# A change to a kernel

A Trainium2 kernel in Tile. Each change is traced through the code before it is run; then its result is given, and at the end why.

## The reference

~~~python
import numpy as np
import jax
import jax.numpy as jnp
def _softmax(x, axis=-1):
    return jax.nn.softmax(x, axis=axis)
def _gelu(x):
    return jax.nn.gelu(x, approximate=True)
def _silu(x):
    return jax.nn.silu(x)
def _sigmoid(x):
    return jax.nn.sigmoid(x)
def _layernorm(x, axis=-1, eps=1e-5):
    m = jnp.mean(x, axis=axis, keepdims=True)
    v = jnp.var(x, axis=axis, keepdims=True)
    return (x - m) / jnp.sqrt(v + eps)
def _scatter_add(tgt, idx, src, axis=0):
    return tgt.at[idx].add(src)
def _segment_sum(src, seg, n):
    return jax.ops.segment_sum(src, seg, n)
kernel_name = 'mk_adj_resnorm_d2_adj_128_096363'
def setup_inputs(seed: int = 0):
    np.random.seed(seed)
    _w = jnp.asarray
    def _rec_inputs():
        import jax
        import jax.numpy as jnp
        _gk = jax.random.key(seed)
        x = -6.503e-05 + 0.07158 * jax.random.normal(jax.random.fold_in(_gk, 1), (2708, 128), jnp.float32)
        _w = (1.0 + jnp.arange(2708, dtype=jnp.float32)) ** -0.5
        _w = _w / _w.mean()
        _pij = jnp.clip(0.0014771 * _w[:, None] * _w[None, :], 0.0, 1.0)
        _a = jax.random.uniform(jax.random.fold_in(_gk, 2), (2708, 2708)) < _pij
        _a = jnp.logical_or(_a, jnp.eye(2708, dtype=bool))
        _af = _a.astype(jnp.float32)
        _af = _af / jnp.maximum(_af.sum(-1, keepdims=True), 1.0)
        adj = _af
        return x, adj
    x, adj = _rec_inputs()
    def _L0_gnn_setup():
        import jax, jax.numpy as jnp
        import numpy as np
        EPS = 1e-05
        MIN_NORM = 1e-15
        def _norm(x):
            return jnp.maximum(jnp.linalg.norm(x, axis=-1, keepdims=True), MIN_NORM)
        def _artanh(x):
            return jnp.arctanh(jnp.clip(x, -1.0 + EPS, 1.0 - EPS))
        def expmap0(u):
            un = _norm(u)
            return jnp.tanh(un) * u / un
        def logmap0(y):
            yn = _norm(y)
            return _artanh(yn) * y / yn
        def mobius_matvec(W, x):
            mx = x @ W
            xn = _norm(x)
            mxn = _norm(mx)
            res = jnp.tanh(mxn / xn * _artanh(xn)) * mx / mxn
            zero = jnp.all(mx == 0.0, axis=-1, keepdims=True)
            return jnp.where(zero, 0.0, res)
        def mobius_scalar_mul(r, x):
            xn = _norm(x)
            return jnp.tanh(r * _artanh(xn)) * x / xn
        def _clamp_abs(x, eps=1e-10):
            return jnp.where(x >= 0.0, jnp.maximum(x, eps), jnp.minimum(x, -eps))
        key = jax.random.key(seed)
        k1, k2, k3 = jax.random.split(key, 3)
        N, D_IN, D_OUT = (8192, 128, 128)
        AVG_DEG = 64.0
        v = 0.1 * jax.random.normal(k1, (N, D_IN), dtype=jnp.float32)
        X = expmap0(v)
        mask = (jax.random.uniform(k2, (N, N)) < AVG_DEG / N).astype(jnp.float32)
        mask = mask + jnp.eye(N, dtype=jnp.float32)
        A_hat = mask / mask.sum(-1, keepdims=True)
        W = jax.random.uniform(k3, (D_IN, D_OUT), dtype=jnp.float32)
        return {'X': X, 'A_hat': A_hat, 'W': W}
    _L0_gnn_all = _L0_gnn_setup()
    _L0_gnn_in = {k: v for k, v in _L0_gnn_all.items() if k in ('W', )}
    del _L0_gnn_all
    def _L1_gnn_setup():
        import jax, jax.numpy as jnp
        import numpy as np
        LN_EPS = 1e-05
        key = jax.random.key(seed)
        ks = jax.random.split(key, 6)
        N, D = (1024, 128)
        return {'node_feats': jax.random.normal(ks[0], (N, D), dtype=jnp.float32), 'adj': jax.random.uniform(ks[1], (N, N), dtype=jnp.float32), 'msg_w': jax.random.normal(ks[2], (D, 2 * D), dtype=jnp.float32) * 0.05, 'msg_b': jax.random.normal(ks[3], (D,), dtype=jnp.float32) * 0.05, 'upd_w': jax.random.normal(ks[4], (D, 2 * D), dtype=jnp.float32) * 0.05, 'upd_b': jax.random.normal(ks[5], (D,), dtype=jnp.float32) * 0.05, 'ln_w': jnp.ones((D,), dtype=jnp.float32), 'ln_b': jnp.zeros((D,), dtype=jnp.float32)}
    _L1_gnn_all = _L1_gnn_setup()
    _L1_gnn_in = {k: v for k, v in _L1_gnn_all.items() if k in ('msg_w', 'msg_b', 'upd_w', 'upd_b', 'ln_w', 'ln_b', )}
    del _L1_gnn_all
    return {
        "x": x,
        "adj": adj,
        "L0_gnn_W": _L0_gnn_in["W"],
        "L1_gnn_msg_w": _L1_gnn_in["msg_w"],
        "L1_gnn_msg_b": _L1_gnn_in["msg_b"],
        "L1_gnn_upd_w": _L1_gnn_in["upd_w"],
        "L1_gnn_upd_b": _L1_gnn_in["upd_b"],
        "L1_gnn_ln_w": _L1_gnn_in["ln_w"],
        "L1_gnn_ln_b": _L1_gnn_in["ln_b"],
    }
def reference(x, adj, L0_gnn_W, L1_gnn_msg_w, L1_gnn_msg_b, L1_gnn_upd_w, L1_gnn_upd_b, L1_gnn_ln_w, L1_gnn_ln_b):
    import jax
    import jax.numpy as jnp
    def _L0_gnn_ref(X, A_hat, W):
        import jax, jax.numpy as jnp
        import numpy as np
        EPS = 1e-05
        MIN_NORM = 1e-15
        def _norm(x):
            return jnp.maximum(jnp.linalg.norm(x, axis=-1, keepdims=True), MIN_NORM)
        def _artanh(x):
            return jnp.arctanh(jnp.clip(x, -1.0 + EPS, 1.0 - EPS))
        def expmap0(u):
            un = _norm(u)
            return jnp.tanh(un) * u / un
        def logmap0(y):
            yn = _norm(y)
            return _artanh(yn) * y / yn
        def mobius_matvec(W, x):
            mx = x @ W
            xn = _norm(x)
            mxn = _norm(mx)
            res = jnp.tanh(mxn / xn * _artanh(xn)) * mx / mxn
            zero = jnp.all(mx == 0.0, axis=-1, keepdims=True)
            return jnp.where(zero, 0.0, res)
        def mobius_scalar_mul(r, x):
            xn = _norm(x)
            return jnp.tanh(r * _artanh(xn)) * x / xn
        def _clamp_abs(x, eps=1e-10):
            return jnp.where(x >= 0.0, jnp.maximum(x, eps), jnp.minimum(x, -eps))
        XW = mobius_matvec(W, X)
        sq = jnp.sum(XW * XW, axis=-1, keepdims=True)
        gamma = 2.0 / jnp.maximum(1.0 - sq, EPS)
        nominator = A_hat @ (gamma * XW)
        denominator = _clamp_abs(A_hat @ (gamma - 1.0))
        two_mean = nominator / denominator
        m = mobius_scalar_mul(0.5, two_mean)
        r = A_hat.sum(-1, keepdims=True)
        AXW = mobius_scalar_mul(r, m)
        return expmap0(jax.nn.relu(logmap0(AXW)))
    def _L1_gnn_ref(node_feats, adj, msg_w, msg_b, upd_w, upd_b, ln_w, ln_b):
        import jax, jax.numpy as jnp
        import numpy as np
        LN_EPS = 1e-05
        D = node_feats.shape[-1]
        s = node_feats @ msg_w[:, :D].T
        d = node_feats @ msg_w[:, D:].T
        messages = jax.nn.gelu(s[:, None, :] + d[None, :, :] + msg_b, approximate=False)
        aggregated = jnp.einsum('ijd,ij->id', messages, adj)
        combined = jnp.concatenate([node_feats, aggregated], axis=-1)
        new_feats = combined @ upd_w.T + upd_b
        h = jax.nn.gelu(new_feats, approximate=False) + node_feats
        mu = jnp.mean(h, axis=-1, keepdims=True)
        var = jnp.var(h, axis=-1, keepdims=True)
        return (h - mu) / jnp.sqrt(var + LN_EPS) * ln_w + ln_b
    x = _layernorm(x + _L0_gnn_ref(x, adj, L0_gnn_W), axis=-1)
    x = _layernorm(x + _L1_gnn_ref(x, adj, L1_gnn_msg_w, L1_gnn_msg_b, L1_gnn_upd_w, L1_gnn_upd_b, L1_gnn_ln_w, L1_gnn_ln_b), axis=-1)
    return x
~~~

## The kernel

This version passes the check below. Parts that the changes do not touch are left out, as marked.

~~~python
from contextlib import ExitStack
import numpy as np
import concourse.bass as bass
import concourse.tile as tile
from concourse import mybir
from concourse.masks import make_identity
from concourse._compat import with_exitstack
F32 = mybir.dt.float32
U32 = mybir.dt.uint32
BF16 = mybir.dt.bfloat16
I32 = mybir.dt.int32
AF = mybir.ActivationFunctionType
OP = mybir.AluOpType
AX = mybir.AxisListType
P = 128
BALL_EPS = 1e-5
MIN_NORM = 1e-15
DEN_EPS = 1e-10
LN_EPS = 1e-5
MAGIC = 1597463007.0
FAR = 6.103033
BREAKS = (11, 18)
CHUNKS = [(0, 16), (16, 22)]
GROUPS = [(0, 8), (8, 6), (14, 4), (18, 2), (20, 2)]
EARLY = 8
SPLIT = 16
RING = 7
def group_of(b):
    if b == 0:
        return [
            [(0, 1, 8), (1, 2, 8)],
            [(2, 4, 8), (4, 6, 4), (6, 8, 4)],
            [(8, 10, 4), (10, 12, 4), (12, 14, 4), (14, 16, 4)],
            [(16, 19, 4), (19, 22, 4)],
        ]
    s = [4, 2, 2, 1] if b == 1 else [2, 1, 1, 1] if b < 9 else [1] * 4
    return [[(0, 4, s[0]), (4, 8, s[1]), (8, 16, s[2]), (16, 22, s[3])]]
TILES = [6, 6, 5, 3, 8, 7, 5, 5, 4, 4, 4, 4, 4, 3, 3, 4, 3, 3, 3, 3, 3, 3, 3, 2, 1]
LATE = [0, 0, 0, 3, 2, 3, 2, 2, 1, 1, 2, 2, 2, 1, 1, 2, 1, 1, 2, 1, 2, 2, 2, 1, 1]
SPAN = 8192.0
def lists():
    out, t, c = [], 0, 0
    for b in range(22):
        for groups in group_of(b):
            n, late = TILES[len(out)], LATE[len(out)]
            wa = 8 * sum(g[2] for g in groups if g[0] < SPLIT)
            wb = 8 * sum(g[2] for g in groups if g[0] >= SPLIT)
            wa, wb = wa + 8 * (wa > 0), wb + 8 * (wb > 0)
            out.append((b, groups, c, wa, wb, t, n, late))
            t += n
            c += wa + wb
    return out, t, c
# ... lines 53 to 63 left out
):
    nc = tc.nc
    N, D = adj.shape[0], P
    assert N % 2 == 0
    NB = (N + P - 1) // P
    NP = NB * P
    rows = [min(P, N - b * P) for b in range(NB)]
    full = NB if rows[-1] == P else NB - 1
    LISTS, NT, NC = lists()
    CMAX = max(v[3] + v[4] for v in LISTS)
    NL = len(LISTS)
    TMAX = max(TILES)
    const = ctx.enter_context(tc.tile_pool(name="const", bufs=1))
    big = ctx.enter_context(tc.tile_pool(name="big", bufs=1))
    sc = ctx.enter_context(tc.tile_pool(name="sc", bufs=1))
    ps = ctx.enter_context(tc.tile_pool(name="ps", bufs=2, space=bass.MemoryType.PSUM))
    pk = const.tile([P, pack.shape[1]], F32, name="pk")
    nc.scalar.dma_start(pk, pack)
    w0_sb, wT, rowvec, o = pk[:, :D], pk[:, D : 5 * D].rearrange("p (i d) -> p i d", d=D), {}, 5 * D
    for name in ("ub", "lw", "lb", "mbr"):
        rowvec[name] = pk[:, o : o + D]
        o += D
    mb, dg = pk[:, o : o + 1], pk[:, o + 1 : o + 1 + NB]
    xT = big.tile([P, NP], F32, name="xT")
    x_sb = big.tile([P, NB, D], F32, name="x_sb")
    for q, (to, of) in enumerate(((xT, x_t), (x_sb.rearrange("p b d -> p (b d)"), x_nm))):
# ... lines 90 to 92 left out
    ident = const.tile([P, P], F32, name="ident")
    make_identity(nc, ident)
    ones = const.tile([P, P], F32, name="ones")
    nc.gpsimd.memset(ones, 1.0)
    nhalf = const.tile([P, 1], F32, name="nhalf")
    nc.gpsimd.memset(nhalf, -0.5)
    ones_b = const.tile([P, P], BF16, name="ones_b")
    nc.gpsimd.memset(ones_b, 1.0)
    tri = const.tile([P, P], BF16, name="tri")
    nc.gpsimd.affine_select(
        tri, ones_b, pattern=[[1, P]], compare_op=OP.is_gt, fill=0.0, base=0, channel_multiplier=-1
    )
    loose = dict(allow_small_or_imprecise_dtypes=True)
    iota = const.tile([P, TMAX * P], F32, name="iota")
    nc.gpsimd.iota(iota, pattern=[[1, TMAX * P]], base=0, channel_multiplier=0, **loose)
    iotaN = const.tile([P, P], F32, name="iotaN")
    nc.gpsimd.tensor_scalar(iotaN, iota[:, :P], float(N), 1.0, op0=OP.mult, op1=OP.add)
    nc.gpsimd.tensor_scalar_add(iota, iota, 0.5)
    place = const.tile([P, TMAX], F32, name="place")
    nc.gpsimd.iota(place, pattern=[[P, TMAX]], base=1, channel_multiplier=1, **loose)
    nc.gpsimd.tensor_scalar(place, place, SPAN, float(SPLIT * P), op0=OP.mult, op1=OP.add)
    zs = []
    for i in range(2):
        z = const.tile([P, CMAX + 1], F32, name=f"z{i}")
        nc.gpsimd.iota(z[:, 0:1], pattern=[[0, 1]], base=0, channel_multiplier=1, **loose)
        nc.gpsimd.tensor_scalar(z[:, 0:1], z[:, 0:1], float(N), 1.0, op0=OP.mult, op1=OP.add)
        zs.append(z)
    key = const.tile([P, SPLIT], I32, name="key")
    nc.gpsimd.iota(key, pattern=[[-1, SPLIT]], base=127 + 23, channel_multiplier=0)
    nc.vector.tensor_scalar(key, key, 23, None, op0=OP.logical_shift_left)
    kd = const.tile([P, SPLIT, P], BF16, name="kd")
    nc.gpsimd.affine_select(
        kd,
        key.bitcast(F32).unsqueeze(2).to_broadcast([P, SPLIT, P]),
        pattern=[[0, SPLIT], [-1, P]],
        compare_op=OP.is_equal,
        fill=0.0,
        base=0,
        channel_multiplier=1,
    )
    mrow = const.tile([1, 4, P], BF16, name="mrow")
    nc.gpsimd.iota(mrow, pattern=[[0, 4], [-1, P]], base=P, channel_multiplier=0, **loose)
    R = big.tile([P, NT, P], F32, name="R")
    J = const.tile([P, NT], U32, name="J")
    V = const.tile([P, NT], F32, name="V")
    rid = const.tile([P, NT], F32, name="rid")
    top = const.tile([P, NC], F32, name="top")
    limit = const.tile([P, NT], F32, name="limit")
    nc.gpsimd.memset(limit, N - 1.0)
    for _, _, _, wa, wb, t0, n, late in LISTS:
        if n > late:
            nc.gpsimd.memset(limit[:, t0 : t0 + n - late], SPLIT * P - 1.0)
    deg = const.tile([P, NL, 3], F32, name="deg")
    nc.gpsimd.memset(deg, 0.0)
    oe = const.tile([P, NL, 2], F32, name="oe")
    signs = const.tile([P, NB], F32, name="signs")
    poss = const.tile([P, NL], F32, name="poss")
    cap = const.tile([P, NL], F32, name="cap")
    least = const.tile([P, NL], F32, name="least")
    for l, (_, _, _, wa, wb, _, n, late) in enumerate(LISTS):
        nc.gpsimd.memset(cap[:, l : l + 1], float(n * P))
        nc.gpsimd.memset(least[:, l : l + 1], float((n - late) * P if wa and wb else 0))
    of_block = {b: [l for l, v in enumerate(LISTS) if v[0] == b] for b in range(NB)}
    def gather(o, src, at):
        nc.gpsimd.indirect_dma_start(
            out=o, out_offset=None, in_=src, in_offset=bass.IndirectOffsetOnAxis(ap=at, axis=0)
        )
    mx = big.tile([P, NB, D], F32, name="mx")
    y = big.tile([P, NB, D + 2], F32, name="y")
    nom = big.tile([P, NB, D + 2], F32, name="nom")
    def bank(name, bufs=2):
        return ps.tile([P, 512], F32, name=name, bufs=bufs)
    def flat(t):
        return t.rearrange("p b d -> p (b d)")
    def wide(t, n):
        return t.unsqueeze(1).to_broadcast([P, n, D])
    count = [0]
    def cols(n):
        count[0] += 1
        return sc.tile([P, n], F32, name=f"c{count[0]}")
    def rsqrt(v, n, pool=None):
        if pool is None:
            h, t, o = cols(n).bitcast(I32), cols(n), cols(n)
        else:
            h = pool.tile([P, n], I32, name="rh")
            t = pool.tile([P, n], F32, name="rt")
            o = pool.tile([P, n], F32, name="ro")
        nc.vector.tensor_scalar(h, v.bitcast(I32), 1, None, op0=OP.arith_shift_right)
        nc.vector.tensor_scalar(o.bitcast(I32), h, -1.0, MAGIC, op0=OP.mult, op1=OP.add)
        for _ in range(3):
            nc.vector.tensor_mul(t, o, o)
            nc.vector.scalar_tensor_tensor(t, t, -0.5, v, op0=OP.mult, op1=OP.mult)
            nc.vector.scalar_tensor_tensor(o, t, 1.5, o, op0=OP.add, op1=OP.mult)
        return o
    def root(ss, n):
        a, o = cols(n), cols(n)
        nc.vector.tensor_scalar_max(a, ss, MIN_NORM * MIN_NORM)
        q = rsqrt(a, n)
        nc.vector.tensor_mul(o, a, q)
        return o, q
    def artanh(v, n):
# ... lines 194 to 207 left out
        return p
    def touch(func, after):
        nc.scalar.activation(cols(1), after[:, 0:1], func)
    stream = ctx.enter_context(tc.tile_pool(name="stream", bufs=2))
    small = ctx.enter_context(tc.tile_pool(name="small", bufs=2))
    edge = ctx.enter_context(tc.tile_pool(name="edge", bufs=2))
    fin = ctx.enter_context(tc.tile_pool(name="fin", bufs=2))
    ss_x, ss_m = cols(NB), cols(NB)
    touch(AF.Ln, ones)
    quads = [(g, min(4, NB - g)) for g in range(0, NB, 4)]
    for g, n in quads:
        mp = bank("kx")
# ... lines 220 to 222 left out
        setup = nc.scalar.copy(flat(mx[:, g : g + n, :]), mp[:, : n * P])
        t = small.tile([P, 4, D], F32, name="work", bufs=3)
        nc.vector.tensor_mul(t[:, :n, :], mx[:, g : g + n, :], mx[:, g : g + n, :])
        nc.vector.tensor_reduce(ss_m[:, g : g + n], t[:, :n, :], axis=AX.X, op=OP.add)
    for b in range(NB):
        t = small.tile([P, D], F32, name="junk")
        setup = nc.scalar.activation(t, x_sb[:, b, :], AF.Square, accum_out=ss_x[:, b : b + 1])
# ... lines 230 to 246 left out
    nc.vector.memset(y[:, :, D + 1 : D + 2], 1.0)
    nc.vector.tensor_scalar(y[:, :, D], v, 2.0, -1.0, op0=OP.mult, op1=OP.add)
    for g, n in quads:
        nc.vector.tensor_mul(
            y[:, g : g + n, :D], mx[:, g : g + n, :], c[:, g : g + n].unsqueeze(2).to_broadcast([P, n, D])
        )
    ss, ssp = cols(NB), cols(NB)
    def layer0(b):
        aT = stream.tile([P, NB, P], F32, name="aT")
        nc.sync.dma_start(aT, adj_t[b])
        sgn = stream.tile([P, NB, P], BF16, name="sgn", bufs=1)
        nc.scalar.activation(sgn, aT, AF.Sign, accum_out=signs[:, b : b + 1])
        op = bank("mp")
        for j in range(NB):
            if j in BREAKS:
                yield
            nc.tensor.matmul(
                op[:, : D + 2], lhsT=aT[:, j, :], rhs=y[:, j, :], start=(j == 0), stop=(j == NB - 1)
            )
        nc.vector.scalar_tensor_tensor(
            nom[:, b, :], y[:, b, :], dg[:, b : b + 1], op[:, : D + 2], op0=OP.mult, op1=OP.add
        )
        v, t = nom[:, b, :D], small.tile([P, D], F32, name="junk")
        nc.scalar.activation(t, v, AF.Square, accum_out=ss[:, b : b + 1])
        t = small.tile([P, D], F32, name="junk_p", bufs=1)
        nc.vector.scalar_tensor_tensor(
            t, v, 0.0, v, op0=OP.max, op1=OP.mult, accum_out=ssp[:, b : b + 1]
        )
        yield sgn
    def keys(l, sgn):
        b, groups, c0, wa, wb, *_ = LISTS[l]
        w = len(groups) * P
        kp = bank("kx")
        nc.tensor.matmul(
            kp[:, :w], lhsT=ones_b[0:1, :], rhs=mrow.rearrange("p g m -> p (g m)")[:, :w], start=True, stop=False
        )
        for i, (j0, j1, _) in enumerate(groups):
            for j in range(j0, j1):
                q = j if j0 < SPLIT else j - SPLIT + 10
                nc.tensor.matmul(
                    kp[:, i * P : (i + 1) * P], lhsT=sgn[:, j, :], rhs=kd[:, q, :], start=False,
                    stop=(i == len(groups) - 1 and j == j1 - 1),
                )
        c = c0 + 8 * (wa > 0)
        for i, (_, _, S) in enumerate(groups):
            seg = kp[:, i * P : (i + 1) * P].rearrange("p (m s) -> p s m", s=S)
            for s in range(S):
                nc.vector.max(top[:, c : c + 8], seg[:, s, :])
                c += 8
        t = small.tile([P, 4 * P], BF16, name="junk_s", bufs=1)
        nc.scalar.activation(t[:, :w], kp[:, :w], AF.Sign, accum_out=poss[:, l : l + 1])
    EXP = 0x7F800000
    def extract(l):
        b, groups, c0, wa, wb, t0, n, late = LISTS[l]
        C = wa + wb
        def tmp(name, dt=F32, w=CMAX):
            return small.tile([P, w], dt, name=name)[:, :C]
# ... lines 304 to 306 left out
        nc.vector.tensor_scalar(
            lead.bitcast(I32)[:, u0:u1], tk.bitcast(I32)[:, u0:u1], EXP, None, op0=OP.bitwise_and
        )
        nc.vector.tensor_tensor(rest[:, u0:u1], tk[:, u0:u1], lead[:, u0:u1], op=OP.subtract)
        if wa:
            nc.vector.max(tk[:, 0:8], rest[:, 8:wa])
# ... lines 313 to 315 left out
        parts = [(k, s) for k, s in ((0, slice(0, wa)), (1, slice(wa, C))) if s.stop > s.start]
# ... lines 317 to 320 left out
        whole = tmp("whole", I32)
        nc.scalar.copy(whole, tk)
        op = bank("sel", 1)
        db = small.tile([P, 3], BF16, name="db")
# ... lines 325 to 328 left out
        mid = small.tile([P, 2], F32, name="mid")
        nc.vector.scalar_tensor_tensor(mid, op[:, 0:2], -2.0, deg[:, l, 1:3], op0=OP.mult, op1=OP.subtract)
        for k, _ in parts:
            first = n - late if k and wa else 0
            dl = deg[:, l, k + 1 : k + 2]
            for k0 in range(first, n, 4):
                k1 = min(n, k0 + 4)
                r0 = small.tile([P, 4 * P], F32, name="work", bufs=3)[:, : (k1 - k0) * P]
# ... lines 337 to 343 left out
        scan, code = tmp("scan"), tmp("code")
        bits, low = tmp("bits", I32), tmp("low", I32)
        nc.vector.tensor_scalar(
            bits, tk.bitcast(I32), 16, 0x7F80, op0=OP.logical_shift_right, op1=OP.bitwise_and
        )
        nc.vector.tensor_scalar(low, whole, 255, None, op0=OP.bitwise_and)
        for k, s in parts:
            nc.vector.tensor_tensor_scan(scan[:, s], m[:, s], m[:, s], oe[:, l, k : k + 1], op0=OP.add, op1=OP.max)
            nc.vector.scalar_tensor_tensor(
                code[:, s], bits[:, s], 17281.0 + 768 * k, low[:, s], op0=OP.subtract, op1=OP.add
            )
        z = zs[l % 2][:, : C + 1]
        nc.vector.scalar_tensor_tensor(z[:, 1:], scan, SPAN, code, op0=OP.mult, op1=OP.add)
        F = small.tile([P, TMAX], U32, name="F", bufs=3)
        step = 512 // (C + 1)
        for k0 in range(0, n, step):
            k1 = min(n, k0 + step)
            w = k1 - k0
            t = slice(t0 + k0, t0 + k1)
# ... lines 363 to 365 left out
            dist = small.tile([P, 512], F32, name="work", bufs=3)[:, : w * C].rearrange("p (t c) -> p t c", t=w)
# ... lines 367 to 370 left out
            near = small.tile([P, TMAX], F32, name="near")[:, :w]
            nc.vector.tensor_reduce(near, dist, axis=AX.X, op=OP.min, apply_absolute_value=True)
            nc.vector.scalar_tensor_tensor(J[:, t], near, -1.0, limit[:, t], op0=OP.add, op1=OP.min)
            nc.vector.scalar_tensor_tensor(
                F[:, k0:k1], J[:, t], float(b * P * N - 1), rid[:, t], op0=OP.add, op1=OP.add
            )
        for t in range(t0, t0 + n):
            gather(V[:, t : t + 1], adj.rearrange("i (j o) -> (i j) o", o=1), F[:, t - t0 : t - t0 + 1])
    x1, x1T = x_sb, xT
    s_nm = mx
    def layer0_end(b0, b1):
        n = b1 - b0
        sb = slice(b0, b1)
        den, r = nom[:, sb, D], nom[:, sb, D + 1]
        di, t, v, e, f = (cols(n) for _ in range(5))
        nc.vector.tensor_scalar_max(di, den, DEN_EPS)
        nc.vector.tensor_scalar_min(t, den, -DEN_EPS)
# ... lines 388 to 407 left out
        nc.vector.tensor_mul(w, w, t)
        un, uq = root(w, n)
        nc.scalar.activation(f, un, AF.Tanh)
        nc.vector.tensor_mul(f, f, uq)
        nc.vector.tensor_mul(f, f, e)
        if b1 < NB:
            touch(AF.Ln, un)
        yield
        st, mv = sc.tile([P, n, 6], F32, name=f"st{b0}"), sc.tile([P, n, 2], F32, name=f"mv{b0}")
        parts = [(g, min(4, b1 - g)) for g in range(b0, b1, 4)]
        for g, gn in parts:
            tm = nom[:, g : g + gn, :D]
            for k in range(gn):
                nc.scalar.activation(nom[:, g + k, :D], nom[:, g + k, :D], AF.Relu, scale=f[:, g + k - b0 : g + k - b0 + 1])
            nc.vector.tensor_add(tm, tm, x_sb[:, g : g + gn, :])
            for k in range(gn):
# ... lines 424 to 429 left out
        for g, gn in parts:
# ... lines 431 to 438 left out
            dt = edge.tile([P, 4, D], F32, name="dt", bufs=1)
            for k0 in range(0, gn, 2):
                n2 = min(2, gn - k0)
                sd = bank("X")
                for k in range(n2):
                    i = slice((g + k0 + k) * P, (g + k0 + k + 1) * P)
                    nc.tensor.matmul(
                        sd[:, 2 * k * D : 2 * (k + 1) * D], lhsT=x1T[:, i], rhs=flat(wT[:, 0:2, :]), start=True, stop=True
                    )
                sd = sd.rearrange("p (b h d) -> p h b d", h=2, d=D)[:, :, :n2, :]
                last["ACT"] = nc.scalar.copy(dt[:, k0 : k0 + n2, :], sd[:, 1])
                i = slice(g + k0, g + k0 + n2)
                nc.vector.tensor_add(s_nm[:, i, :], sd[:, 0], wide(rowvec["mbr"], n2))
            nc.sync.dma_start(
                table[g * P : (g + gn) * P, :].rearrange("(b p) d -> p b d", p=P), dt[:, :gn, :]
            )
            last["DVE"] = nc.vector.tensor_add(nom[:, g : g + gn, :D], s_nm[:, g : g + gn, :], dt[:, :gn, :])
    last = {}
    ends, found, placed = [], [], []
    with tc.issue_after(setup.ins):
        for b in range(NB):
            work = layer0(b)
            next(work)
            for x in placed:
                next(x, None)
            placed = []
            next(work)
            for x in found:
                next(x)
            placed, found = found, []
            sgn = next(work)
            for l in of_block[b]:
                keys(l, sgn)
                found.append(extract(l))
            if b == 0 or b == NB - 1:
                for x in found:
                    next(x)
                    next(x, None)
                for x in placed:
                    next(x, None)
                found, placed = [], []
            for e in ends:
                next(e, None)
            for b0, b1 in CHUNKS:
                if b == b1 - 1 and b1 < NB:
                    ends.append(layer0_end(b0, b1))
                    next(ends[-1])
    for e in ends:
        for _ in e:
            pass
    with tc.high_priority():
        for _ in layer0_end(*CHUNKS[-1]):
            pass
    gd = nom
    for ins in last.values():
        ctx.enter_context(tc.issue_after(ins.ins))
    for g, n in quads:
        nc.scalar.activation(gd[:, g : g + n, :D], gd[:, g : g + n, :D], AF.Gelu)
        for k in range(n):
            nc.scalar.mul(gd[:, g + k, :D], gd[:, g + k, :D], dg[:, g + k : g + k + 1])
    xlb = y
    for g, n in quads:
        nc.vector.tensor_add(xlb[:, g : g + n, :D], x1[:, g : g + n, :], wide(rowvec["lb"], n))
    def moments(v, st, mv, ks, k0=0):
        for k in ks:
            nc.vector.bn_stats(st[:, k - k0, :], v[:, k, :])
            nc.vector.bn_aggr(mv[:, k, :], st[:, k - k0, :])
    def inverse_root(ve, n, pool, last):
        if not last:
            return rsqrt(ve, n, pool)
        o = pool.tile([P, n], F32, name="ro")
        nc.gpsimd.tensor_tensor(o, ve, nhalf[:, 0:1].to_broadcast([P, n]), op=OP.pow)
        return o
    def update(h, k, b, ags):
        up = bank("sel", 1)
        s = slice(b * P, (b + 1) * P)
        nc.tensor.matmul(up[:, :D], lhsT=x1T[:, s], rhs=wT[:, 2, :], start=True, stop=False)
        for ag in ags:
            nc.tensor.matmul(up[:, :D], lhsT=ag, rhs=wT[:, 3, :], start=False, stop=False)
        nc.tensor.matmul(up[:, :D], lhsT=ones[0:1, :], rhs=rowvec["ub"][0:1, :], start=False, stop=True)
        nc.scalar.activation(h[:, k, :], up[:, :D], AF.Gelu)
    def finish(h, b0, n, pool, last):
        mv = mvs.pop(b0)
        ve = pool.tile([P, n], F32, name="ve1")
# ... lines 523 to 525 left out
        st = pool.tile([P, n, 6], F32, name="st1")
        mw = pool.tile([P, n, 2], F32, name="mv1")
# ... lines 528 to 534 left out
        ve = pool.tile([P, n], F32, name="ve1")
# ... lines 536 to 538 left out
        if not last:
            nb = pool.tile([P, n], F32, name="nb")
# ... lines 541 to 550 left out
    def first(h, b0, n, pool, k):
        if k == 0:
            mvs[b0] = pool.tile([P, n, 2], F32, name="mv0")
        st = pool.tile([P, 1, 6], F32, name="st0")
        nc.vector.tensor_add(h[:, k, :], h[:, k, :], x1[:, b0 + k, :])
        moments(h, st, mvs[b0], [k], k)
    def node(h, k, b, b0, n, ag, more, pool):
        agT = edge.tile([P, P], F32, name="agT")
        nc.scalar.copy(agT, ag[:, :P])
        yield
        update(h, k, b, [agT, *more])
        yield
        first(h, b0, n, pool, k)
        if k == n - 1:
            yield
            yield from finish(h, b0, n, pool, last=(b == NB - 1))
    queue = []
    def step():
        for g in list(queue):
            if next(g, queue) is queue:
                queue.remove(g)
    def ring(w):
        return edge.tile([P, 4, P], F32, name="dd", bufs=RING)[:, :w, :]
    def messages(b, ag, tiles, first, final, bins, room=ring):
        for q, k0 in enumerate(range(0, len(tiles), 4)):
            ts = tiles[k0 : k0 + 4]
            w = len(ts)
            dd = room(w)
            X = bank(bins[q % len(bins)]).rearrange("p (t d) -> p t d", d=D)[:, :w, :]
            rv = edge.tile([P, 4, P], F32, name="rv", bufs=3)
            for k, t in enumerate(ts):
                gather(dd[:, k, :], table[: SPLIT * P] if t in soon else table, J[:, t : t + 1])
                nc.tensor.matmul(X[:, k, :], lhsT=R[:, t, :], rhs=s_nm[:, b, :], start=True, stop=True)
                nc.vector.tensor_scalar(
                    rv[:, k, :], iotaN, rid[:, t : t + 1], V[:, t : t + 1], op0=OP.is_equal, op1=OP.mult
                )
            nc.vector.tensor_tensor(dd, X, dd, op=OP.add)
            nc.scalar.activation(dd, dd, AF.Gelu)
            for k in range(w):
                nc.tensor.matmul(
                    ag[:, :P],
                    lhsT=dd[:, k, :],
                    rhs=rv[:, k, :],
                    start=(first and k0 == 0 and k == 0),
                    stop=(final and k0 + k == len(tiles) - 1),
                )
            step()
    def own(b, ag):
        nc.tensor.matmul(ag[:, :P], lhsT=gd[:, b, :D], rhs=ident, start=True, stop=False)
    early, late, soon = {}, {}, set()
    for b in range(NB):
        spans = [(t0, t0 + n - lt, t0 + n) for l in of_block[b] for *_, t0, n, lt in [LISTS[l]]]
        early[b] = [t for a, e, _ in spans for t in range(a, e)]
        late[b] = [t for _, e, z in spans for t in range(e, z)]
        soon.update(early[b])
    slab, quads_in = stream.tile([P, NB, P], F32, name="aT"), [0, 0]
    def roomy(w):
        quads_in[0] += 1
        if quads_in[0] <= RING:
            return ring(w)
        quads_in[1] += w
        return slab[:, quads_in[1] - w : quads_in[1], :]
    for b in range(EARLY):
        ag = bank("ag", 1)
        own(b, ag)
        messages(b, ag, early[b], False, True, ["X"], roomy)
        nc.scalar.copy(gd[:, b, :D], ag[:, :P])
    for g0, gn in GROUPS:
        h = gd[:, g0 : g0 + gn, :D]
        for b in range(g0, g0 + gn):
            ag = bank("mp")
            if b < EARLY:
                messages(b, ag, late[b], True, True, ["X", "kx"])
            else:
                own(b, ag)
                messages(b, ag, early[b] + late[b], False, True, ["X", "kx"])
            queue.append(node(h, b - g0, b, g0, gn, ag, [gd[:, b, :D]] if b < EARLY else [], fin))
    while queue:
        step()
    bad = sc.tile([P, NL], F32, name="bad")
    nc.vector.tensor_add(bad, oe[:, :, 1], deg[:, :, 2])
    nc.vector.tensor_tensor(bad, bad, cap, op=OP.is_gt)
    low_ = sc.tile([P, NL], F32, name="low_")
    nc.vector.tensor_tensor(low_, oe[:, :, 1], least, op=OP.is_lt)
    nc.vector.tensor_add(bad, bad, low_)
    runs = []
# ... lines 637 to 643 left out
        for c0, _, wa, wb, k in runs
        for s in ([slice(0, 8)] if wa else []) + ([slice(wa + wb - 8, wa + wb)] if wb else [])
    ]
    bad1 = sc.tile([P, len(seconds) + 2], F32, name="bad1")
    for i, v in enumerate(seconds):
        k = v.shape[1]
        f = small.tile([P, NL, 8], F32, name="bits3")[:, :k, :]
        nc.vector.tensor_scalar(f.bitcast(I32), v.bitcast(I32), EXP, None, op0=OP.bitwise_and)
# ... lines 652 to 658 left out
    flags = sc.tile([P, 2], F32, name="flags")
# ... lines 660 to 664 left out
    cnt = sc.tile([P, 2], F32, name="cnt")
# ... lines 666 to 670 left out
    tot = sc.tile([P, 4], F32, name="tot")
# ... lines 672 to 675 left out
    flag = sc.tile([P, 1], I32, name="flag")
    nc.vector.tensor_copy(flag, tot[:, 0:1])
    dense = nc.values_load(flag[0:1, 0:1], min_val=0, max_val=2 * P + 1)
    with tc.If(dense > 0):
        with tc.tile_pool(name="dn", bufs=1) as dn:
            room = R.rearrange("p t i -> p (t i)")
            dT, sT, agT, row = (room[:, k * NP : (k + 1) * NP] for k in range(4))
            ge = flat(mx)
            nc.vector.memset(agT, 0.0)
            for c0 in range(0, NP, 512):
                c1_ = min(NP, c0 + 512)
                dp = bank("mp")
                nc.tensor.matmul(dp[:, : c1_ - c0], lhsT=wT[:, 1, :], rhs=x1T[:, c0:c1_], start=True, stop=True)
                nc.vector.tensor_copy(dT[:, c0:c1_], dp[:, : c1_ - c0])
                sp = bank("kx")
                nc.tensor.matmul(sp[:, : c1_ - c0], lhsT=wT[:, 0, :], rhs=x1T[:, c0:c1_], start=True, stop=True)
                nc.vector.tensor_scalar_add(sT[:, c0:c1_], sp[:, : c1_ - c0], mb)
            with tc.For_i(0, N, 1) as i:
                nc.sync.dma_start(row[:, :N], adj[bass.ds(i, 1), :].to_broadcast([P, N]))
                nc.scalar.activation(ge[:, :N], dT[:, :N], AF.Gelu, bias=sT[:, bass.ds(i, 1)])
                nc.vector.tensor_mul(ge[:, :N], ge[:, :N], row[:, :N])
                nc.vector.tensor_reduce(agT[:, bass.ds(i, 1)], ge[:, :N], axis=AX.X, op=OP.add)
            for b in range(NB):
                h = dn.tile([P, 1, D], F32, name="h")
# ... lines 700 to 703 left out
_INS = [
# ... lines 705 to 714 left out
def by_partition(a, w):
    n = a.shape[0]
    nb = (n + P - 1) // P
    whole = np.zeros((nb * P, w), a.dtype)
    whole[:n] = a.reshape(n, w)
    return whole.reshape(nb, P, w).transpose(1, 0, 2).reshape(P, nb * w)
# ... lines 721 to 723 left out
    whole = np.zeros((nb * P, nb * P), adj.dtype)
# ... lines 725 to 729 left out
    parts = [w0] + [w[:, h * P : (h + 1) * P].T for w in (msg_w, upd_w) for h in (0, 1)]
# ... lines 731 to 738 left out
def kernel(**inputs):
# ... lines 740 to 746 left out
    def put(name, a):
        a = _np.ascontiguousarray(a)
        arrays[f"in_{name}_dram"] = a
        return nc.dram_tensor(f"in_{name}_dram", a.shape, _mybir.dt.from_np(a.dtype), kind="ExternalInput").ap()
# ... lines 751 to 754 left out
    table = nc.dram_tensor("table_dram", (-(-shape[0] // P) * P, P), F32, kind="Internal").ap()
    out = nc.dram_tensor("out_0_dram", shape, _mybir.dt.from_np(_np.dtype("float32")), kind="ExternalOutput").ap()
# ... lines 757 to 767 left out
~~~

## The check

Each version is built for the chip and then run in the instruction-level simulator with its race detector on. The run must end, and the outputs must be finite and agree with the reference within bounds. A version can fail by a data race, a semaphore race, a deadlock, NaN or inf, wrong values, a read of memory that it has not written, or a refusal by the build. The simulator fills memory that was never written with NaN and refuses most reads of bytes that still belong to an earlier tile. Tile gives a tile its slot at its first write; tiles of one tag take their slots in the order in which the code first writes them, while other ready work may be reordered; a deadlock over slots is found when the kernel is built.

## Change 1, to the kernel above

~~~diff
--- before.py
+++ after.py
@@ -20,10 +20,11 @@
 MAGIC = 1597463007.0
 FAR = 6.103033
 BREAKS = (11, 18)
-CHUNKS = [(0, 16), (16, 22)]
+CHUNKS = [(0, 10), (10, 17), (17, 22)]
 GROUPS = [(0, 8), (8, 6), (14, 4), (18, 2), (20, 2)]
 EARLY = 8
-SPLIT = 16
+FETCH = 14
+SPLIT, BITS = 10, 16
 RING = 7
 def group_of(b):
     if b == 0:
@@ -34,9 +35,9 @@
             [(16, 19, 4), (19, 22, 4)],
         ]
     s = [4, 2, 2, 1] if b == 1 else [2, 1, 1, 1] if b < 9 else [1] * 4
-    return [[(0, 4, s[0]), (4, 8, s[1]), (8, 16, s[2]), (16, 22, s[3])]]
+    return [[(0, 4, s[0]), (4, 10, s[1]), (10, 16, s[2]), (16, 22, s[3])]]
 TILES = [6, 6, 5, 3, 8, 7, 5, 5, 4, 4, 4, 4, 4, 3, 3, 4, 3, 3, 3, 3, 3, 3, 3, 2, 1]
-LATE = [0, 0, 0, 3, 2, 3, 2, 2, 1, 1, 2, 2, 2, 1, 1, 2, 1, 1, 2, 1, 2, 2, 2, 1, 1]
+LATE = [0, 0, 4, 3, 3, 3, 2, 2, 2, 2, 2, 2, 2, 1, 2, 2, 2, 2, 2, 2, 2, 2, 2, 1, 1]
 SPAN = 8192.0
 def lists():
     out, t, c = [], 0, 0
@@ -110,21 +111,21 @@
     nc.gpsimd.tensor_scalar_add(iota, iota, 0.5)
     place = const.tile([P, TMAX], F32, name="place")
     nc.gpsimd.iota(place, pattern=[[P, TMAX]], base=1, channel_multiplier=1, **loose)
-    nc.gpsimd.tensor_scalar(place, place, SPAN, float(SPLIT * P), op0=OP.mult, op1=OP.add)
+    nc.gpsimd.tensor_scalar(place, place, SPAN, float(BITS * P), op0=OP.mult, op1=OP.add)
     zs = []
     for i in range(2):
         z = const.tile([P, CMAX + 1], F32, name=f"z{i}")
         nc.gpsimd.iota(z[:, 0:1], pattern=[[0, 1]], base=0, channel_multiplier=1, **loose)
         nc.gpsimd.tensor_scalar(z[:, 0:1], z[:, 0:1], float(N), 1.0, op0=OP.mult, op1=OP.add)
         zs.append(z)
-    key = const.tile([P, SPLIT], I32, name="key")
-    nc.gpsimd.iota(key, pattern=[[-1, SPLIT]], base=127 + 23, channel_multiplier=0)
+    key = const.tile([P, BITS], I32, name="key")
+    nc.gpsimd.iota(key, pattern=[[-1, BITS]], base=127 + 23, channel_multiplier=0)
     nc.vector.tensor_scalar(key, key, 23, None, op0=OP.logical_shift_left)
-    kd = const.tile([P, SPLIT, P], BF16, name="kd")
+    kd = const.tile([P, BITS, P], BF16, name="kd")
     nc.gpsimd.affine_select(
         kd,
-        key.bitcast(F32).unsqueeze(2).to_broadcast([P, SPLIT, P]),
-        pattern=[[0, SPLIT], [-1, P]],
+        key.bitcast(F32).unsqueeze(2).to_broadcast([P, BITS, P]),
+        pattern=[[0, BITS], [-1, P]],
         compare_op=OP.is_equal,
         fill=0.0,
         base=0,
@@ -169,7 +170,7 @@
     count = [0]
     def cols(n):
         count[0] += 1
-        return sc.tile([P, n], F32, name=f"c{count[0]}")
+        return sc.tile([P, NB], F32, name=f"c{count[0]}")[:, :n]
     def rsqrt(v, n, pool=None):
         if pool is None:
             h, t, o = cols(n).bitcast(I32), cols(n), cols(n)
@@ -250,19 +251,21 @@
         nc.vector.tensor_mul(
             y[:, g : g + n, :D], mx[:, g : g + n, :], c[:, g : g + n].unsqueeze(2).to_broadcast([P, n, D])
         )
-    ss, ssp = cols(NB), cols(NB)
+    ss, ssp = (sc.tile([P, NB], F32, name=name) for name in ("ss", "ssp"))
+    products = []
     def layer0(b):
         aT = stream.tile([P, NB, P], F32, name="aT")
         nc.sync.dma_start(aT, adj_t[b])
         sgn = stream.tile([P, NB, P], BF16, name="sgn", bufs=1)
         nc.scalar.activation(sgn, aT, AF.Sign, accum_out=signs[:, b : b + 1])
-        op = bank("mp")
+        op = bank("mp", 3)
         for j in range(NB):
             if j in BREAKS:
                 yield
-            nc.tensor.matmul(
+            p = nc.tensor.matmul(
                 op[:, : D + 2], lhsT=aT[:, j, :], rhs=y[:, j, :], start=(j == 0), stop=(j == NB - 1)
             )
+        products.append(p)
         nc.vector.scalar_tensor_tensor(
             nom[:, b, :], y[:, b, :], dg[:, b : b + 1], op[:, : D + 2], op0=OP.mult, op1=OP.add
         )
@@ -282,7 +285,7 @@
         )
         for i, (j0, j1, _) in enumerate(groups):
             for j in range(j0, j1):
-                q = j if j0 < SPLIT else j - SPLIT + 10
+                q = j if j0 < SPLIT else j - NB + BITS
                 nc.tensor.matmul(
                     kp[:, i * P : (i + 1) * P], lhsT=sgn[:, j, :], rhs=kd[:, q, :], start=False,
                     stop=(i == len(groups) - 1 and j == j1 - 1),
@@ -300,7 +303,7 @@
         b, groups, c0, wa, wb, t0, n, late = LISTS[l]
         C = wa + wb
         def tmp(name, dt=F32, w=CMAX):
-            return small.tile([P, w], dt, name=name)[:, :C]
+            return small.tile([P, w], dt, name=name, bufs=2 if name in ("m", "whole") else 1)[:, :C]
         tk = top[:, c0 : c0 + C]
         u0, u1 = 8 * (wa > 0), C - 8 * (wb > 0)
         lead, rest = tmp("lead"), tmp("rest")
@@ -350,7 +353,7 @@
         for k, s in parts:
             nc.vector.tensor_tensor_scan(scan[:, s], m[:, s], m[:, s], oe[:, l, k : k + 1], op0=OP.add, op1=OP.max)
             nc.vector.scalar_tensor_tensor(
-                code[:, s], bits[:, s], 17281.0 + 768 * k, low[:, s], op0=OP.subtract, op1=OP.add
+                code[:, s], bits[:, s], 17281.0 + P * (NB - BITS) * k, low[:, s], op0=OP.subtract, op1=OP.add
             )
         z = zs[l % 2][:, : C + 1]
         nc.vector.scalar_tensor_tensor(z[:, 1:], scan, SPAN, code, op0=OP.mult, op1=OP.add)
@@ -376,11 +379,13 @@
             )
         for t in range(t0, t0 + n):
             gather(V[:, t : t + 1], adj.rearrange("i (j o) -> (i j) o", o=1), F[:, t - t0 : t - t0 + 1])
-    x1, x1T = x_sb, xT
+    x1, x1T, gd = x_sb, xT, nom
     s_nm = mx
     def layer0_end(b0, b1):
         n = b1 - b0
         sb = slice(b0, b1)
+        count[0] = 0
+        touch(AF.Ln, ones)
         den, r = nom[:, sb, D], nom[:, sb, D + 1]
         di, t, v, e, f = (cols(n) for _ in range(5))
         nc.vector.tensor_scalar_max(di, den, DEN_EPS)
@@ -410,8 +415,6 @@
         nc.scalar.activation(f, un, AF.Tanh)
         nc.vector.tensor_mul(f, f, uq)
         nc.vector.tensor_mul(f, f, e)
-        if b1 < NB:
-            touch(AF.Ln, un)
         yield
         st, mv = sc.tile([P, n, 6], F32, name=f"st{b0}"), sc.tile([P, n, 2], F32, name=f"mv{b0}")
         parts = [(g, min(4, b1 - g)) for g in range(b0, b1, 4)]
@@ -446,59 +449,18 @@
                         sd[:, 2 * k * D : 2 * (k + 1) * D], lhsT=x1T[:, i], rhs=flat(wT[:, 0:2, :]), start=True, stop=True
                     )
                 sd = sd.rearrange("p (b h d) -> p h b d", h=2, d=D)[:, :, :n2, :]
-                last["ACT"] = nc.scalar.copy(dt[:, k0 : k0 + n2, :], sd[:, 1])
+                nc.scalar.copy(dt[:, k0 : k0 + n2, :], sd[:, 1])
                 i = slice(g + k0, g + k0 + n2)
                 nc.vector.tensor_add(s_nm[:, i, :], sd[:, 0], wide(rowvec["mbr"], n2))
             nc.sync.dma_start(
                 table[g * P : (g + gn) * P, :].rearrange("(b p) d -> p b d", p=P), dt[:, :gn, :]
             )
-            last["DVE"] = nc.vector.tensor_add(nom[:, g : g + gn, :D], s_nm[:, g : g + gn, :], dt[:, :gn, :])
-    last = {}
-    ends, found, placed = [], [], []
-    with tc.issue_after(setup.ins):
-        for b in range(NB):
-            work = layer0(b)
-            next(work)
-            for x in placed:
-                next(x, None)
-            placed = []
-            next(work)
-            for x in found:
-                next(x)
-            placed, found = found, []
-            sgn = next(work)
-            for l in of_block[b]:
-                keys(l, sgn)
-                found.append(extract(l))
-            if b == 0 or b == NB - 1:
-                for x in found:
-                    next(x)
-                    next(x, None)
-                for x in placed:
-                    next(x, None)
-                found, placed = [], []
-            for e in ends:
-                next(e, None)
-            for b0, b1 in CHUNKS:
-                if b == b1 - 1 and b1 < NB:
-                    ends.append(layer0_end(b0, b1))
-                    next(ends[-1])
-    for e in ends:
-        for _ in e:
-            pass
-    with tc.high_priority():
-        for _ in layer0_end(*CHUNKS[-1]):
-            pass
-    gd = nom
-    for ins in last.values():
-        ctx.enter_context(tc.issue_after(ins.ins))
-    for g, n in quads:
-        nc.scalar.activation(gd[:, g : g + n, :D], gd[:, g : g + n, :D], AF.Gelu)
-        for k in range(n):
-            nc.scalar.mul(gd[:, g + k, :D], gd[:, g + k, :D], dg[:, g + k : g + k + 1])
+            nc.vector.tensor_add(gd[:, g : g + gn, :D], s_nm[:, g : g + gn, :], dt[:, :gn, :])
+            nc.scalar.activation(gd[:, g : g + gn, :D], gd[:, g : g + gn, :D], AF.Gelu)
+            for k in range(g, g + gn):
+                nc.scalar.mul(gd[:, k, :D], gd[:, k, :D], dg[:, k : k + 1])
+            yield
     xlb = y
-    for g, n in quads:
-        nc.vector.tensor_add(xlb[:, g : g + n, :D], x1[:, g : g + n, :], wide(rowvec["lb"], n))
     def moments(v, st, mv, ks, k0=0):
         for k in ks:
             nc.vector.bn_stats(st[:, k - k0, :], v[:, k, :])
@@ -554,9 +516,9 @@
         st = pool.tile([P, 1, 6], F32, name="st0")
         nc.vector.tensor_add(h[:, k, :], h[:, k, :], x1[:, b0 + k, :])
         moments(h, st, mvs[b0], [k], k)
-    def node(h, k, b, b0, n, ag, more, pool):
+    def node(h, k, b, b0, n, more, pool=fin):
         agT = edge.tile([P, P], F32, name="agT")
-        nc.scalar.copy(agT, ag[:, :P])
+        nc.scalar.copy(agT, sums.pop(b)[:, :P])
         yield
         update(h, k, b, [agT, *more])
         yield
@@ -569,32 +531,6 @@
         for g in list(queue):
             if next(g, queue) is queue:
                 queue.remove(g)
-    def ring(w):
-        return edge.tile([P, 4, P], F32, name="dd", bufs=RING)[:, :w, :]
-    def messages(b, ag, tiles, first, final, bins, room=ring):
-        for q, k0 in enumerate(range(0, len(tiles), 4)):
-            ts = tiles[k0 : k0 + 4]
-            w = len(ts)
-            dd = room(w)
-            X = bank(bins[q % len(bins)]).rearrange("p (t d) -> p t d", d=D)[:, :w, :]
-            rv = edge.tile([P, 4, P], F32, name="rv", bufs=3)
-            for k, t in enumerate(ts):
-                gather(dd[:, k, :], table[: SPLIT * P] if t in soon else table, J[:, t : t + 1])
-                nc.tensor.matmul(X[:, k, :], lhsT=R[:, t, :], rhs=s_nm[:, b, :], start=True, stop=True)
-                nc.vector.tensor_scalar(
-                    rv[:, k, :], iotaN, rid[:, t : t + 1], V[:, t : t + 1], op0=OP.is_equal, op1=OP.mult
-                )
-            nc.vector.tensor_tensor(dd, X, dd, op=OP.add)
-            nc.scalar.activation(dd, dd, AF.Gelu)
-            for k in range(w):
-                nc.tensor.matmul(
-                    ag[:, :P],
-                    lhsT=dd[:, k, :],
-                    rhs=rv[:, k, :],
-                    start=(first and k0 == 0 and k == 0),
-                    stop=(final and k0 + k == len(tiles) - 1),
-                )
-            step()
     def own(b, ag):
         nc.tensor.matmul(ag[:, :P], lhsT=gd[:, b, :D], rhs=ident, start=True, stop=False)
     early, late, soon = {}, {}, set()
@@ -603,28 +539,99 @@
         early[b] = [t for a, e, _ in spans for t in range(a, e)]
         late[b] = [t for _, e, z in spans for t in range(e, z)]
         soon.update(early[b])
-    slab, quads_in = stream.tile([P, NB, P], F32, name="aT"), [0, 0]
-    def roomy(w):
-        quads_in[0] += 1
-        if quads_in[0] <= RING:
-            return ring(w)
-        quads_in[1] += w
-        return slab[:, quads_in[1] - w : quads_in[1], :]
-    for b in range(EARLY):
-        ag = bank("ag", 1)
-        own(b, ag)
-        messages(b, ag, early[b], False, True, ["X"], roomy)
-        nc.scalar.copy(gd[:, b, :D], ag[:, :P])
-    for g0, gn in GROUPS:
-        h = gd[:, g0 : g0 + gn, :D]
-        for b in range(g0, g0 + gn):
-            ag = bank("mp")
-            if b < EARLY:
-                messages(b, ag, late[b], True, True, ["X", "kx"])
-            else:
-                own(b, ag)
-                messages(b, ag, early[b] + late[b], False, True, ["X", "kx"])
-            queue.append(node(h, b - g0, b, g0, gn, ag, [gd[:, b, :D]] if b < EARLY else [], fin))
+    def fours(parts, before):
+        v = [(b, t, t == ts[0], t == ts[-1], before) for b, ts in parts for t in ts]
+        return [v[k : k + 4] for k in range(0, len(v), 4)]
+    work = fours([(b, early[b]) for b in range(EARLY)], True)
+    ahead = len(work)
+    work += fours([(b, late[b] if b < EARLY else early[b] + late[b]) for b in range(NB)], False)
+    rooms, sums, whole = [], {}, []
+    done = [0]
+    group = {b: (g0, gn) for g0, gn in GROUPS for b in range(g0, g0 + gn)}
+    def fetch():
+        if len(rooms) < (len(work) if whole else ahead):
+            dd = edge.tile([P, 4, P], F32, name="dd", bufs=RING)
+            for k, (_, t, *_) in enumerate(work[len(rooms)]):
+                gather(dd[:, k, :], table[: SPLIT * P] if t in soon else table, J[:, t : t + 1])
+            rooms.append(dd)
+    def messages():
+        q, ts = done[0], work[done[0]]
+        done[0] += 1
+        w = len(ts)
+        dd = rooms[q][:, :w, :]
+        X = bank("kx" if q >= ahead and q % 2 else "X").rearrange("p (t d) -> p t d", d=D)[:, :w, :]
+        rv = edge.tile([P, 4, P], F32, name="rv", bufs=3)
+        for k, (b, t, *_) in enumerate(ts):
+            nc.tensor.matmul(X[:, k, :], lhsT=R[:, t, :], rhs=s_nm[:, b, :], start=True, stop=True)
+            nc.vector.tensor_scalar(
+                rv[:, k, :], iotaN, rid[:, t : t + 1], V[:, t : t + 1], op0=OP.is_equal, op1=OP.mult
+            )
+        nc.vector.tensor_tensor(dd, X, dd, op=OP.add)
+        nc.scalar.activation(dd, dd, AF.Gelu)
+        for k, (b, t, first, final, before) in enumerate(ts):
+            mine = before or b >= EARLY
+            if first:
+                while len(sums) > 2:
+                    step()
+                sums[b] = bank("mp", 3)
+                if mine:
+                    own(b, sums[b])
+            nc.tensor.matmul(
+                sums[b][:, :P], lhsT=dd[:, k, :], rhs=rv[:, k, :], start=(first and not mine), stop=final
+            )
+            if final and before:
+                nc.scalar.copy(gd[:, b, :D], sums.pop(b)[:, :P])
+            elif final:
+                g0, gn = group[b]
+                queue.append(node(gd[:, g0 : g0 + gn, :D], b - g0, b, g0, gn, [gd[:, b, :D]] if b < EARLY else []))
+        fetch()
+        step()
+    ends, found, placed = [], [], []
+    with tc.issue_after(setup.ins):
+        for b in range(NB):
+            block = layer0(b)
+            next(block)
+            for x in placed:
+                next(x, None)
+            placed = []
+            next(block)
+            for x in found:
+                next(x)
+            placed, found = found, []
+            sgn = next(block)
+            for l in of_block[b]:
+                keys(l, sgn)
+                found.append(extract(l))
+            if b == 0 or b == NB - 1:
+                for x in found:
+                    next(x)
+                    next(x, None)
+                for x in placed:
+                    next(x, None)
+                found, placed = [], []
+            for e in ends:
+                next(e, None)
+                next(e, None)
+            if b >= FETCH:
+                fetch()
+            for b0, b1 in CHUNKS:
+                if b == b1 - 1 and b1 < NB:
+                    ends.append(layer0_end(b0, b1))
+                    next(ends[-1])
+    for e in ends:
+        for _ in e:
+            pass
+    for _ in layer0_end(*CHUNKS[-1]):
+        with tc.issue_after(products[-1].ins):
+            for _ in range(2):
+                messages()
+    whole.append(True)
+    while len(rooms) < done[0] + RING:
+        fetch()
+    for g, n in quads:
+        nc.vector.tensor_add(xlb[:, g : g + n, :D], x1[:, g : g + n, :], wide(rowvec["lb"], n))
+    while done[0] < len(work):
+        messages()
     while queue:
         step()
     bad = sc.tile([P, NL], F32, name="bad")
@@ -684,7 +691,7 @@
             nc.vector.memset(agT, 0.0)
             for c0 in range(0, NP, 512):
                 c1_ = min(NP, c0 + 512)
-                dp = bank("mp")
+                dp = bank("mp", 3)
                 nc.tensor.matmul(dp[:, : c1_ - c0], lhsT=wT[:, 1, :], rhs=x1T[:, c0:c1_], start=True, stop=True)
                 nc.vector.tensor_copy(dT[:, c0:c1_], dp[:, : c1_ - c0])
                 sp = bank("kx")
~~~

### Trace

1. Hunks in order.
 - Constants: `CHUNKS` has three spans, `SPLIT` is 10, `BITS` 16, `FETCH` 14.
 - `group_of` cuts at 4, 10, 16; `LATE` is retuned.
 - `place`, `key` and `kd` take `BITS`.
 - `cols` tiles are all NB wide, and `count` restarts in `layer0_end`; `ss`, `ssp` get their own names.
 - `layer0` uses bank `mp` with 3 slots and records `products`.
 - `keys` and `code` have new offset formulas.
 - `tmp` has one slot except for `m` and `whole`.
 - `layer0_end` now does Gelu and `dg` scaling per part, with a yield after each. The `last` ordering and `high_priority` go.
 - Messages become a flat list `work` of quads, with `fetch()` ahead of `messages()` and `sums` in `mp`. The `ag` tag and the slab go.
 - The dense path uses `bank("mp", 3)`.

2. Do the PSUM tags fit? Printed tags are now `mp` 3, `kx` 2, `X` 2, `sel` 1, which is 8 banks of 2 KiB. Before it was 2+2+2+1+1, also 8. The partition's 16 KiB is exactly filled.

3. Does `q` stay inside `kd`? For j0 < 10, q = j, at most 9. Otherwise q = j - 22 + 16 = j - 6: j=10 gives 4, j=15 gives 9, j=21 gives 15. `kd` has 16 planes. List 2 of block 0 has groups 8-10, 10-12, 12-14, 14-16: q is 8,9 then 4..9. No group crosses 10 (4-10 ends there, 10-16 begins there), so bits in one column stay distinct.

4. Is the decoded index right? The exponent is 150-q, and `bits` is 128(150-q). With `low` = 128-m, code = 2047-128q-m. For k=0 this is 2047-128j-m. For k=1, `P * (NB - BITS)` = 768 is subtracted and q = j-6, again 2047-128j-m. `place` carries 2048, so the distance is 128j+m+1 and `near - 1` gives the column. For edges, a wrong rank lies 8192 away, so at least 8192-2708 = 5484, never nearer. Correct for j=0, 10 and 21.

5. Widths. List 2: wa = 8·4+8 = 40, wb = 8·12+8 = 104, C = 144, up from 136. `keys` writes from c0+8: 32 columns for k=0 end at 40, then 96 more end at 136, leaving the last 8 for k=1 seconds. This matches `u0`, `u1`. `step` = 512//145 = 3; 3·144 = 432 fits `dist`. `zs` is sized by the new CMAX.

6. `LATE` and `limit`. Early tiles clamp J to 1279. Could k=1 edges fall into an early tile? `least` holds (n-late)·128 and `oe < least` raises `bad`, which leads to the dense branch. List 2 expects about 165 edges in columns 1024..1279 against one early tile of 128. Block 1 expects about 675 against 640; block 4 about 385 against 384, which is near. Exact counts cannot be formed here. A miss sends the kernel to the dense path, which computes the same function, rather than to wrong indices. The lines that form `oe` are left out.

7. Does restarting `count` reuse a live column? Each `cN` has one slot. `ss` and `ssp`, which outlive setup, have their own names. Chunk 0 starts at the end of b=9. At b=10 its two `next` calls emit part 0, at b=11 parts 4 and 8. Chunk 1 starts at b=16 and emits part 10 at b=17 and part 14 at b=18. Chunk 2 starts after both are drained. No two chunks overlap, and messages before `whole` create no node, so they take no `cols`. Setup columns such as `ss_x` show no printed reader after `y`. Part of `layer0_end` is left out.

8. One slot for `tmp`. In the loop, list b-2 is finished before list b-1 begins. At b=21, list 21 runs both phases before list 20's second phase. So list 20's tiles that cross the yield need two slots. Printed second-phase readers are `whole` and `m`, both with bufs=2; `scan`, `code`, `bits` and `low` are born there. The rest of `extract` is not printed.

9. Order of gathers against `table`. `fetch` starts at b=14 and reads `table[: 1280]`. Rows 0..1279 are written by chunk 0, whose last part is emitted at b=11. J for those tiles comes from blocks 0..7, extracted by b=9. Full-table gathers need `whole`, appended after the last chunk. Every read follows its write in code, and Tile places the waits.

10. Can the `dd` ring deadlock? Early tiles are 13+5+4+3+3+2+2+2 = 34, so `ahead` = 9. Fetches at b=14..21 make 8 tiles, but `RING` = 7. The eighth gather needs tile 0 released, and tile 0's last reader is in `messages()`, later in code. Does that reader depend on the eighth gather? It needs `R`, `s_nm[:, 0]`, an `X` bank, `rv`, an `mp` bank and `gd[:, 0]`. The `X` tiles before it belong to chunks 0 and 1, and the `mp` tiles before it to `layer0`. None waits for the eighth gather. The `issue_after` edge goes to block 21's last product, also independent. Other ready work may pass the blocked gather, so the chain resolves. This is the oddest count in the change.

11. Later fetches. The last chunk yields four times, so 8 messages run, under 9. Message 0 fetches tile 8, and then `ahead` stops it. After `whole`, rooms grow to 8+7 = 15, 7 live. Afterwards each message fetches one after using one. `rooms[q]` always exists.

12. `sums` and `mp`. In the early phase each is popped at its final tile. Later, `while len(sums) > 2: step()` leaves at most 2 before a new allocation, and only finished sums, all queued, can be waiting; each `step` pops them. Three slots suffice and the loop ends. Late tiles per block are 7,3,3,2,2,2,2,2, so two nodes at most finish in a quad; the tail finals 62, 64, 65 split likewise. `agT` with 2 slots holds.

13. Accumulation flags. For `mine`, `own` gives start=True, then the matmuls give start=False. Otherwise the first tile starts. Each sum has a bank alone, so no other group's `first_mm` clears its bits; the Trainium skill's PSUM page makes the clear cover the whole bank, and that is avoided. A quad that spans blocks switches banks only. Every block has at least one tile, so each sum gets a start and a stop.

14. `gd` aliasing. Gelu and `dg` scaling of `nom` come after that chunk's own reads. `own(b)` for b<8 follows chunk 0, and for b>=8 it follows all chunks. `update` reads `gd[:, b, :D]` as `more` before overwriting the same slice. `xlb` is filled after the last product and before any `finish`.

15. Operands and space. `nc.gpsimd` still touches no PSUM. `cols(n)[:, :n]` slices are unit step. Space: `tmp` halves for most names, column tags are shared, and CMAX adds 32 bytes per tile. Growth is small, so no sum is needed.

16. Weighing. No fault closes on the printed lines. The riskiest new access is the eighth `dd` gather into a ring of 7; it is closed by the fact that `nc.vector.tensor_tensor(dd, X, dd, op=OP.add)` and the matmuls of message 0 wait for nothing behind that gather. Remaining doubt lies in unseen cross-yield tiles, unseen readers of setup columns, and a run through the slow dense branch. The forecast is that it passes.

Verdict before the run: it passes the check (chance of passing: 76 in 100).

### Result

The version passed the check.

## Why change 1 passed

A near version produced NaN or inf:

~~~text
NonfiniteError: table_dram has 10496 nan elements, 64.0625% of the runs that the gather moves
~~~

From that version to this one:

~~~diff
--- before.py
+++ after.py
@@ -546,9 +546,9 @@
     ahead = len(work)
     work += fours([(b, late[b] if b < EARLY else early[b] + late[b]) for b in range(NB)], False)
-    rooms, sums = [], {}
+    rooms, sums, whole = [], {}, []
     done = [0]
     group = {b: (g0, gn) for g0, gn in GROUPS for b in range(g0, g0 + gn)}
     def fetch():
-        if len(rooms) < len(work):
+        if len(rooms) < (len(work) if whole else ahead):
             dd = edge.tile([P, 4, P], F32, name="dd", bufs=RING)
             for k, (_, t, *_) in enumerate(work[len(rooms)]):
@@ -626,4 +626,7 @@
             for _ in range(2):
                 messages()
+    whole.append(True)
+    while len(rooms) < done[0] + RING:
+        fetch()
     for g, n in quads:
         nc.vector.tensor_add(xlb[:, g : g + n, :D], x1[:, g : g + n, :], wide(rowvec["lb"], n))
~~~

The riskiest point is a gather that stands in the code before the write it needs. Tile orders a read only behind writes already issued, so code order decides here. After block 21, `rooms` holds 8 quads; message 0 fetches `work[8]`, the last of the `ahead` = 9 early quads. Those read only `table[: SPLIT * P]`, 1280 rows, all written by chunk (0, 10). At the last chunk's first `yield`, none of its `table` rows is written. There `if len(rooms) < (len(work) if whole else ahead):` makes message 1 fetch nothing. `whole.append(True)` comes after the last part, and the `while` loop then refills to `done[0] + RING`.

The near version tested only `len(work)`. Message 1 therefore fetched `work[9]`, block 0's first four late tiles, from the full `table`. Their `limit` is `N - 1.0`, so an index can be clamped to row 2707, which the part at block 21 writes last. The message fits a gather of 128 rows: 10496 / 128 = 82 rows, and 82 / 128 = 64.0625%. Which gather it was is not named; one of these late tiles is likely. The rule comes from the code's order and the message.

On a chip. No chip run of this version is shown, and a pass in the simulator leaves that open.

The trace in hindsight. The forecast was right. Step 9 decided it with "Full-table gathers need `whole`", and step 11 counted the stop at `ahead`: 8 quads after the loop, the ninth by message 0, 8 messages under 9. The pass settles the ring doubt of step 10 for the build: eight `dd` tiles over `RING` = 7 gave no deadlock. It also settles that the reused columns of step 7 and the single-slot temporaries of step 8 broke nothing in this run; both steps rested in part on left-out lines. Step 6 rested on expected edge counts; whether the dense branch ran is not shown by the result.

To carry over. When gathers are issued ahead of the phase that fills their DRAM table, count the prefetches at each yield and check that none reads, clamped indices included, rows whose write comes later in the code.
